# A change to a kernel

A Trainium2 kernel in raw Bass. Each change is traced through the code before it is run; then its result is given, and at the end why.

## The inputs

From the reference program:

~~~python
kernel_name = 'mk_vit_tower_cls_d2_tok_img256_r4_68784e'
~~~

The reference program's inputs, by name, type and shape:

~~~text
x: float32 [128, 1, 96, 96]
cls_tok: float32 [1, 1, 64]
L0_tok_W: float32 [7, 64]
L0_tok_b: float32 [64]
L0_attn_base_phases: float32 [2048, 64]
L0_attn_Wk1: float32 [64, 64]
L0_attn_bk1: float32 [64]
L0_attn_Wk2: float32 [64, 32]
L0_attn_bk2: float32 [32]
L0_attn_Wq1: float32 [64, 64]
L0_attn_bq1: float32 [64]
L0_attn_Wq2: float32 [64, 32]
L0_attn_bq2: float32 [32]
L0_attn_Wvc: float32 [64, 64]
L0_attn_bvc: float32 [64]
L0_attn_Wvp: float32 [64, 64]
L0_attn_bvp: float32 [64]
L0_attn_Wg1: float32 [64, 16]
L0_attn_bg1: float32 [16]
L0_attn_Wg2: float32 [16, 2]
L0_attn_bg2: float32 [2]
L0_attn_ln_g: float32 [64]
L0_attn_ln_b: float32 [64]
L0_attn_Wo: float32 [64, 64]
L0_attn_bo: float32 [64]
L0_ffn_Wg: float32 [8, 64]
L0_ffn_bg: float32 [8]
L0_ffn_W1: float32 [8, 256, 64]
L0_ffn_b1: float32 [8, 256]
L0_ffn_W2: float32 [8, 64, 256]
L0_ffn_b2: float32 [8, 64]
L1_attn_nu_log: float32 [64]
L1_attn_theta_log: float32 [64]
L1_attn_gamma_log: float32 [64]
L1_attn_B_re: float32 [64, 64]
L1_attn_B_im: float32 [64, 64]
L1_attn_C_re: float32 [64, 64]
L1_attn_C_im: float32 [64, 64]
L1_ffn_ln1_w: float32 [64]
L1_ffn_ln2_w: float32 [64]
L1_ffn_wq: float32 [64, 64]
L1_ffn_wk: float32 [32, 64]
L1_ffn_wv: float32 [32, 64]
L1_ffn_wo: float32 [64, 64]
L1_ffn_router_w: float32 [8, 64]
L1_ffn_w1: float32 [8, 170, 64]
L1_ffn_w2: float32 [8, 64, 170]
L1_ffn_w3: float32 [8, 170, 64]
~~~

## The kernel

This version passes the check below. Parts that the changes do not touch are left out, as marked.

~~~python
import numpy as np
import concourse.bass as bass
from concourse import mybir
from contextlib import ExitStack
F32 = mybir.dt.float32
F32R = mybir.dt.float32r
ALU = mybir.AluOpType
ACT = mybir.ActivationFunctionType
AX = mybir.AxisListType
B = 128
D = 64
L = 65
T = 5
NT = L // T
TOK = T * B
HALF = TOK // 2
E = 8
BG = 8
NBG = B // BG
IMG = 96
GRID = 8
# ... lines 22 to 25 left out
def need(eng, sem, value):
    if not isinstance(value, int) or value > 0:
        eng.wait_ge(sem, value)
def take_waits(eng, taken):
    eng.sem_inc(taken, 1)
class Room:
# ... lines 32 to 34 left out
    def sb(self, name, shape, dt=F32):
        return self.ctx.enter_context(self.nc.sbuf_tensor(f"{self.phase}_{name}", shape, dt))
    def ps(self, name, rows, cols):
        banks = -(-cols // 512)
        return self.ctx.enter_context(self.nc.psum_tensor(f"{self.phase}_{name}", [rows, banks * 512], F32))
    def sems(self, names):
        new = [self.nc.alloc_semaphore(f"{self.phase}_{n}") for n in names.split()]
        self.mine += new
        return new
# ... lines 44 to 48 left out
        self.eng, self.sem, self.total, self.k, self.i, self.per = eng, sem, 0, 0, 0, 0
# ... lines 50 to 53 left out
        self.total, self.i, self.k, self.per = self.total + steps * self.per, 0, 0, 0
    def leave_straight(self):
        assert not self.per
        self.total, self.k = self.total + self.k, 0
# ... lines 58 to 69 left out
    chain.link(dve.tensor_reduce(mean, src, axis=AX.X, op=ALU.add))
# ... lines 71 to 73 left out
    chain.link(dve.tensor_reduce(var, sq, axis=AX.X, op=ALU.add))
# ... lines 75 to 89 left out
NH, HD = 4, 16
# ... lines 91 to 97 left out
def columns(widths):
    out, at = {}, 0
# ... lines 100 to 103 left out
def tokenizer(nc, x, dram_early, dram_middle, dram_late, early, middle, late, h, minus_half, nT):
    NR = 32
    CI = 8
    NBUF = 4
    ROUNDS = B // (NBUF * 2 * CI)
    ec, _ = columns(EARLY)
    with ExitStack() as ctx:
        def sb(name, shape, dt=F32):
            return ctx.enter_context(nc.sbuf_tensor(name, shape, dt))
        def sem(name):
            return ctx.enter_context(nc.semaphore(name))
# ... lines 115 to 117 left out
        psY = [ctx.enter_context(nc.psum_tensor(f"ps_rows{k}", [IMG, CI, NR], F32)) for k in range(2)]
# ... lines 119 to 124 left out
        cols_mm, cols_out, tok_mm, tok_out, cls_out, half_set, blank, ones = (
            sem(n) for n in ("cols_mm", "cols_out", "tok_mm", "tok_out", "cls_out", "half_set", "blank", "ones"))
        with nc.Block() as block:
            @block.sync
            def _(sp):
                sp.dma_start(early[:, ec["rowsT"]], dram_early[:, ec["rowsT"]]).then_inc(rows_in, 16)
                def load(n, k):
                    for rows in rows_mm:
                        need(sp, rows, (n - 1) * NBUF + k + 1)
                    at = (n * NBUF + k) * 2 * CI
# ... lines 135 to 210 left out
        sb = Room(nc, ctx, "attention0").sb
# ... lines 212 to 219 left out
def project0(nc, early, c, h, n_all, minus_half, nT, phi, gate_diff):
    with ExitStack() as ctx:
        room = Room(nc, ctx, "project0")
        sb, ps = room.sb, room.ps
# ... lines 224 to 235 left out
        act_taken, = room.sems("act_taken")
# ... lines 237 to 265 left out
                def step(g, ahead):
                    relu(g)
                    if ahead:
                        norm(g + 2)
                    phase(g)
# ... lines 271 to 292 left out
                def step(g, more):
                    act.wait_ge(p_A, g + 1)
                    need(act, p_B, g)
                    act.activation(tanh1[:, :], psA[:, 0:TOK], ACT.Tanh).then_inc(p_tanh1, 1)
                    if more:
                        keep_norm(g + 1)
                    act.wait_ge(p_B, g + 1)
                    need(act, p_abs, g)
                    act.activation(tanh2[:, :], psB[:, 0:TOK], ACT.Tanh, bias=early[:, c["bkq2"]]).then_inc(p_tanh2, 1)
# ... lines 302 to 348 left out
                def step(g, more):
                    gates_first_layer(g)
                    if more:
                        transposes(g + 1)
                    second_layer(g)
                    gates_second_layer(g, more)
                    if more:
                        first_layer(g + 1)
# ... lines 357 to 372 left out
def content0(nc, early, c, nT, phi, gate_diff, gates, cs, cs_diag):
    HB = BG // 2
    with ExitStack() as ctx:
        room = Room(nc, ctx, "content0")
        sb, ps = room.sb, room.ps
        kf, qf = sb("key_feat", [128, BG, L]), sb("query_feat", [128, BG, L])
        nTb = sb("nT_batches", [128, BG, L])
        val, score = sb("values", [128, BG, D]), sb("scores", [128, BG, L])
        ang, turns = sb("ang", [128, L]), sb("turns", [128, L])
        cs_norm, th = sb("cs_norm", [128, L]), sb("gate_tanh", [B, L])
        psV, psS, psO = ps("psV", L, BG * D), ps("psS", L, 1024), ps("psO", D, 1024)
        psV = psV[:, :].rearrange("s (b d) -> s b d", d=D)
        psS = psS[:, :].rearrange("s (k n) -> s k n", k=2)
        psO = psO[:, :].rearrange("d (k n) -> d k n", k=2)
        (c_blank, c_step, c_feat, c_nTb, c_V, c_val, c_S, c_score, c_O, c_out, c_ang, c_cs, c_tanh, c_tab) = room.sems(
            "blank step feat nTb V val S score O out ang cs tanh tab")
        def batches(t, i, rows=slice(0, 64)):
            return t[rows, :].rearrange("p (t b) -> p t b", b=B)[:, :, bass.ds(i * BG, BG)]
        with nc.Block() as block:
# ... lines 392 to 398 left out
            def _(act):
# ... lines 400 to 407 left out
                def values(i):
                    act.wait_ge(c_V, i + 1)
                    need(act, c_O, i)
                    act.copy(val[0:L, :, :], psV[:, :, :]).then_inc(c_val, 1)
# ... lines 412 to 420 left out
            def _(pe):
                def values(i):
                    pe.wait_ge(c_nTb, i + 1)
                    need(pe, c_val, i)
                    for b in range(BG):
                        last = pe.matmul(psV[:, b, :], nTb[:, b, :], early[:, c["wvc"]], start=True, stop=True)
                    last.then_inc(c_V, 1)
                def scores(i):
                    pe.wait_ge(c_feat, i * 2 + 2)
                    need(pe, c_score, i * 2)
                    for b in range(BG):
                        last = pe.matmul(psS[:, b // HB, (b % HB) * L:(b % HB + 1) * L], kf[:, b, :], qf[:, b, :],
                                         start=True, stop=True)
                    last.then_inc(c_S, 1)
# ... lines 435 to 451 left out
            def _(dve):
# ... lines 453 to 461 left out
                dve.tensor_tensor(cs_diag[:, :, :], early[:, c["stack2"]].unsqueeze(1).to_broadcast([128, L, D]),
                                  cs_norm[:, :].unsqueeze(2).to_broadcast([128, L, D]), ALU.mult).then_inc(c_tab, 1)
                def take_norm(i):
                    need(dve, c_V, i)
                    dve.tensor_copy(nTb[:, :, :].rearrange("p b t -> p t b"), batches(nT, i, slice(0, 128))).then_inc(c_nTb, 1)
# ... lines 467 to 474 left out
                def keep_outputs(i):
                    dve.wait_ge(c_O, i + 1)
                    for k in range(2):
                        out = phi[0:64, :].rearrange("p (t b) -> p b t", b=B)[:, bass.ds(i * BG + k * HB, HB), :]
                        last = dve.tensor_copy(out, psO[:, k, 0:HB * L].rearrange("s (b t) -> s b t", t=L))
                    last.then_inc(c_out, 1)
# ... lines 481 to 490 left out
def combine0(nc, early, c, h, n_all, minus_half, nT, content, gates, cs, cs_diag):
    with ExitStack() as ctx:
        room = Room(nc, ctx, "combine0")
        sb, ps = room.sb, room.ps
# ... lines 495 to 500 left out
        psP, psN = ps("psP", 128, TOK), ps("psN", 64, TOK)
        psQ, psC, psW = (ps(name, B, T * D)[:, 0:T * D].rearrange("b (t d) -> b t d", d=D)
                         for name in ("psQ", "psC", "psW"))
        (m_step, m_ones, m_P, m_z, m_Q, m_ct, m_C, m_pos, m_con, m_rstd_asked, m_rstd, m_normed, m_N, m_NT,
         m_W, m_sum, m_h, m_taken) = room.sems(
             "step ones P z Q ct C pos con rstd_asked rstd normed N NT W sum h taken")
        act_taken, = room.sems("act_taken")
        with nc.Block() as block:
# ... lines 509 to 514 left out
            def _(dve):
                chain = Chain(dve, m_step)
                def sums(g):
                    dve.wait_ge(m_P, g + 1)
                    need(dve, m_Q, g)
                    for t in range(T):
                        ins = dve.scalar_tensor_tensor(z[:, t, :], psP[:, t * B:(t + 1) * B],
# ... lines 522 to 525 left out
                        else:
                            ins.then_inc(m_z, 1)
# ... lines 528 to 543 left out
                def residual(g):
# ... lines 545 to 547 left out
                    dve.tensor_tensor(mix2[:, :, :], psW[:, :, :], n_all[:, tile, :], ALU.add).then_inc(m_sum, 1)
                    dve.wait_ge(m_sum, g + 1)
                    dve.tensor_tensor(h[:, tile, :], h[:, tile, :], mix2[:, :, :], ALU.add).then_inc(m_h, 1)
# ... lines 551 to 570 left out
            def _(act):
                def content_tile(g):
                    need(act, m_C, g)
                    take_waits(act, act_taken)
                    act.copy(ct[:, :], content[:, bass.ds(g * TOK, TOK)]).then_inc(m_ct, 1)
                def transposed_norm(g):
                    act.wait_ge(m_N, g + 1)
                    need(act, m_W, g)
                    act.activation(normedT[0:D, :], psN[:, 0:TOK], ACT.Identity, bias=early[0:D, c["lnb"]],
                                   scale=early[0:D, c["lng"]]).then_inc(m_NT, 1)
# ... lines 581 to 589 left out
            def _(pe):
# ... lines 591 to 597 left out
                def streams(g):
# ... lines 599 to 601 left out
                    take_waits(pe, m_taken)
# ... lines 603 to 610 left out
                def projection(g):
                    pe.wait_ge(m_normed, g + 1)
                    need(pe, m_NT, g)
                    take_waits(pe, m_taken)
# ... lines 615 to 636 left out
    for at, (values, place, top) in enumerate(((val, first, m1), (left, second, m2))):
        over = lambda x: x.unsqueeze(2).to_broadcast([B, T, E])
        yield from chain.spread(dve.tensor_reduce(top, values, axis=AX.X, op=ALU.max))
        yield from chain.spread(dve.tensor_tensor(eq, values, over(top), ALU.is_equal))
        yield from chain.spread(dve.tensor_tensor(ranked, eq, descend, ALU.mult))
        yield from chain.spread(dve.tensor_reduce(best, ranked, axis=AX.X, op=ALU.max))
# ... lines 643 to 646 left out
def over_bodies(eng, body, chain=None, per=0):
# ... lines 648 to 665 left out
def moe(nc, layer, late, early, src, resid, out, minus_half):
# ... lines 667 to 676 left out
    col_of, piece_ends, at = {}, [], 0
# ... lines 678 to 697 left out
        for half in range(2):
# ... lines 699 to 705 left out
    with ExitStack() as ctx:
        room = Room(nc, ctx, f"moe{layer}")
        sb, ps = room.sb, room.ps
# ... lines 709 to 723 left out
        MBANKS = 2 - layer
        psM = ps("psM", 128, MBANKS * 512)
        LOGITS_AT = TOK if layer == 0 else 128
        logits_ps = psM[:, LOGITS_AT:LOGITS_AT + 2 * T * E].rearrange("b (t x e) -> b t e x", x=2, e=E)
        (step, w_hi_set, w_lo_set, rstd_asked, rstd, n_set, hi_set, lo_set, T_mm, nTr_set, L_mm,
         L_read, exp_asked, exp_set, routed, up_mm, gate_mm, hid_act, hid_dve, down_mm, y_out, out_mm, scaled_set,
         summed, added, stored, pool_step, act_taken) = room.sems(
# ... lines 731 to 735 left out
        def wait_evicted(eng, g, u):
# ... lines 737 to 740 left out
        def wait_ring(eng, g, u):
# ... lines 742 to 760 left out
        with nc.Block() as block:
            @block.gpsimd
            def _(pool):
# ... lines 764 to 766 left out
                def add_up(g):
                    for t in range(T):
                        pool.wait_ge(scaled_set, g * T + (t + 1))
                        chain.link(pool.tensor_tensor(sum4[:, t, :], scaled[:, t, 0:4 * D], scaled[:, t, 4 * D:8 * D], ALU.add))
                        pool.sem_inc(summed, 1)
# ... lines 772 to 774 left out
                    pool.tensor_tensor(tile, tile, sum1[:, :, :], ALU.add).then_inc(added, 1)
# ... lines 776 to 788 left out
            def _(sp):
                if layer == 1:
                    with sp.Fori(0, NT) as g:
                        sp.wait_ge(added, g + 1)
                        sp.dma_start(out[:, bass.ds(g * T, T), :], resid[:, bass.ds(g * T, T), :]).then_inc(stored, 16)
                    sp.wait_ge(stored, 16 * NT)
            @block.scalar
            def _(act):
# ... lines 797 to 803 left out
                def high_parts(g):
                    act.wait_ge(n_set, g + 1)
                    need(act, T_mm, g * len(TURNS))
                    act.copy(split[:, :, 0:D].bitcast(F32R), nrm[:, :, :]).then_inc(hi_set, 1)
                def keep_transposed(g, slot, part):
                    t0, t1 = TURNS[part]
                    act.wait_ge(T_mm, g * len(TURNS) + (part + 1))
                    take_waits(act, act_taken)
                    act.copy(nTr[slot][:, t0 * B:t1 * B], psM[:, 0:(t1 - t0) * B]).then_inc(nTr_set, 1)
                def exponentials(g):
                    act.wait_ge(exp_asked, g + 1)
                    if layer == 0:
                        act.activation(tiny["ex"][:, :], tiny["diff"][:, :], ACT.Exp).then_inc(exp_set, 1)
                    else:
                        act.activation(small["prob"][:, :, :], small["d"][:, :, :], ACT.Tanh, scale=0.5).then_inc(exp_set, 1)
                def read_y(g, slot, p):
# ... lines 820 to 823 left out
                    if layer == 0:
                        ins = act.activation(dst, psY, ACT.Identity, bias=late[:, c["b2"]][:, p:p + 1])
                    else:
                        ins = act.copy(dst, psY)
                    ins.then_inc(y_out, 1)
# ... lines 829 to 866 left out
            def _(dve):
                chain = Chain(dve, step)
                def norm(g):
# ... lines 870 to 878 left out
                    dve.tensor_scalar(var, var, 1.0 / D, EPS_LN if layer == 0 else EPS_RMS, ALU.mult, ALU.add).then_inc(rstd_asked, 1)
# ... lines 880 to 886 left out
                    dve.tensor_tensor(split[:, :, D:], nrm[:, :, :], split[:, :, 0:D], ALU.subtract).then_inc(lo_set, 1)
# ... lines 888 to 893 left out
                def ask_routing(g):
                    dve.wait_ge(L_mm, g + 1)
                    dve.tensor_reduce(S["val"], logits_ps, axis=AX.X, op=ALU.add).then_inc(L_read, 1)
                    yield
                    dve.wait_ge(L_read, g + 1)
                    if layer == 0:
                        yield from chain.spread(dve.tensor_tensor(S["val"], S["val"],
                                                                  late[:, c["gbias0"]].unsqueeze(1).to_broadcast([B, T, E]), ALU.add))
                        yield from top_two(dve, chain, S["val"], (S["eq"], S["ranked"], S["left"], V["best"], S["first"],
                                           S["second"], V["m1"], V["m2"]), descend, 3e38)
                        dve.tensor_tensor(V["diff"], V["m2"], V["m1"], ALU.subtract).then_inc(exp_asked, 1)
# ... lines 905 to 909 left out
                def end_routing(g):
                    dst = weights[:, bass.ds(g * T, T), :]
                    if layer == 0:
                        dve.wait_ge(exp_set, g + 1)
# ... lines 914 to 918 left out
                        dve.tensor_tensor(dst, S["first"], S["second"], ALU.add).then_inc(routed, 1)
                    else:
# ... lines 921 to 930 left out
                        dve.wait_ge(exp_set, g + 1)
                        yield from chain.spread(dve.tensor_scalar(S["val"], S["prob"], -1.0, 1.0, ALU.mult, ALU.add))
                        yield from chain.spread(dve.reciprocal(S["eq"], S["val"]))
                        yield from chain.spread(dve.scalar_tensor_tensor(S["val"], S["prob"], 1.0, S["eq"], ALU.add, ALU.mult))
# ... lines 935 to 951 left out
                def evict(g, u):
# ... lines 953 to 958 left out
                    elif on_dve[u]:
# ... lines 960 to 962 left out
                        dve.tensor_scalar(hid[hid_of[u]][:, :], psU[u % 4][:, 0:HALF], late[:, c["b1"]][:, k:k + 1],
                                          0.0, ALU.add, ALU.max).then_inc(hid_dve, 1)
# ... lines 965 to 985 left out
                for n, end in enumerate(piece_ends + [NUP + E]):
# ... lines 987 to 992 left out
                    if layer == 0:
                        dve.tensor_tensor(dst, late[:, src_cols], high.bitcast(F32), ALU.subtract).then_inc(w_lo_set, 1)
                    else:
                        dve.scalar_tensor_tensor(dst, late[:, src_cols], late[:, c["ln2"]], high.bitcast(F32),
                                                 ALU.mult, ALU.subtract).then_inc(w_lo_set, 1)
# ... lines 998 to 1008 left out
            def _(pe):
# ... lines 1010 to 1020 left out
                def logits(g, slot):
                    pe.wait_ge(nTr_set, (g + 1) * len(TURNS))
                    need(pe, scaled_set, (g - 1) * T)
                    for t in range(T):
                        at = LOGITS_AT + t * 2 * E
                        last = pe.matmul(psM[:, at:at + 2 * E], nTr[slot][:, t * B:(t + 1) * B], w_gate[:, :], start=True, stop=True)
                    last.then_inc(L_mm, 1)
                def up(g, slot, u, first_tile=False):
                    p, half, chunk = units[u]
                    moving = nTr[slot][:, half * HALF:(half + 1) * HALF]
                    if u == 0 or layer == 1 and half == 1 and units[u - 1][1] == 0:
                        pe.wait_ge(nTr_set, g * len(TURNS) + (half + 1 if layer == 1 else 1))
# ... lines 1033 to 1060 left out
                def token_major(g, slot, t):
# ... lines 1062 to 1064 left out
                    for p in range(PAIRS):
                        at = 512 * (t % MBANKS) + p * 128
# ... lines 1067 to 1099 left out
def recurrence(nc, late, early, h, minus_half):
    c, ec = columns(LATE)[0], columns(EARLY)[0]
    with ExitStack() as ctx:
        room = Room(nc, ctx, "recur")
        sb, ps = room.sb, room.ps
# ... lines 1105 to 1108 left out
        n_tile, nT = sb("n_tile", [B, T, D]), sb("nT", [128, L * B])
# ... lines 1110 to 1112 left out
        psS = [ps(f"psS{k}", 128, B) for k in range(2)]
        (step, exps, ang_set, trig_set, tables, rstd_asked, rstd, n_set, T_mm, nT_set, S_mm, s_set, Y_mm, added, taken, blank) = \
            room.sems("step exps ang_set trig_set tables rstd_asked rstd n_set T_mm nT_set S_mm s_set Y_mm added taken blank")
        ident = early[:, ec["ident"]]
        with nc.Block() as block:
            @block.gpsimd
            def _(pool):
                pool.memset(in_w[64:, :], 0.0).then_inc(blank, 1)
                for g in range(NT):
                    pool.memset(nT[64:, g * TOK:(g + 1) * TOK], 0.0).then_inc(blank, 1)
# ... lines 1123 to 1126 left out
            def _(act):
                act.activation(modulus[:, :], late[:, c["nu"]], ACT.Exp).then_inc(exps, 1)
                act.wait_ge(exps, 1)
                act.activation(modulus[:, :], modulus[:, :], ACT.Exp, scale=-1.0).then_inc(exps, 1)
                act.activation(theta[:, :], late[:, c["theta"]], ACT.Exp).then_inc(exps, 1)
                act.activation(in_w[0:64, :], late[0:64, c["gamma"]], ACT.Exp).then_inc(exps, 1)
                act.wait_ge(ang_set, 1)
                act.activation(trig[:, :], ang[:, :], ACT.Sin).then_inc(trig_set, 1)
                with act.Fori(0, NT) as g:
                    for t in range(T):
                        act.wait_ge(S_mm, g * T + (t + 1))
                        act.copy(s[:, t, :], psS[t % 2][:, 0:B]).then_inc(s_set, 1)
            @block.tensor
            def _(pe):
                def transposes(g):
                    pe.wait_ge(n_set, g + 1)
                    need(pe, nT_set, g)
                    take_waits(pe, taken)
# ... lines 1145 to 1149 left out
                def states(g, more):
# ... lines 1151 to 1153 left out
                    take_waits(pe, taken)
                    enter(g, 0)
                    for t in range(T):
                        need(pe, s_set, g * T + t)
                        pe.matmul(psS[t % 2][:, 0:B], lam[:, :], s[:, (t - 1) % T, :], start=False, stop=True).then_inc(S_mm, 1)
# ... lines 1159 to 1176 left out
            def _(dve):
# ... lines 1178 to 1185 left out
                def keep_transposed(g):
                    dve.wait_ge(T_mm, g + 1)
                    dve.tensor_copy(tiles(nT, g)[0:D, :], psT[:, 0:TOK]).then_inc(nT_set, 1)
                def residual(g):
                    dve.wait_ge(Y_mm, g + 1)
                    tile = h[:, bass.ds(g * T, T), :].rearrange("b t d -> b (t d)")
                    dve.tensor_tensor(tile, tile, psY[:, 0:T * D], ALU.add).then_inc(added, 1)
# ... lines 1193 to 1202 left out
                chain.link(dve.tensor_tensor(trig[:, :], trig[:, :], modulus[:, 0:1].to_broadcast([128, 2]), ALU.mult))
                chain.link(dve.tensor_scalar(lam_part[:, :], late[:, c["rotJ"]], trig[:, 0:1], None, ALU.mult))
                dve.scalar_tensor_tensor(lam[:, :], ident, trig[:, 1:2], lam_part[:, :], ALU.mult, ALU.add).then_inc(tables, 1)
# ... lines 1206 to 1212 left out
                with dve.Fori(0, NT - 2) as g:
# ... lines 1214 to 1220 left out
def attention1(nc, late, early, h, x, minus_half):
    with ExitStack() as ctx:
        sb = Room(nc, ctx, "attention1").sb
        nT, qx, kx = sb("nT", [128, L * B]), sb("queries", [128, L * B]), sb("keys", [128, L * B])
        project1(nc, late, early, h, x, minus_half, nT, qx, kx)
        heads1(nc, late, early, nT, qx, kx)
        output1(nc, late, h, x, nT)
def project1(nc, late, early, h, x, minus_half, nT, qx, kx):
    c, ec = columns(LATE)[0], columns(EARLY)[0]
    with ExitStack() as ctx:
        room = Room(nc, ctx, "project1")
        sb, ps = room.sb, room.ps
# ... lines 1233 to 1235 left out
        (step, rstd_asked, rstd, x_set, rms_asked, rms, n_set, T_mm, nT_set, Q_mm, q_set, K_mm, k_parts_set, F_mm, k_set, taken, blank) = \
            room.sems("step rstd_asked rstd x_set rms_asked rms n_set T_mm nT_set Q_mm q_set K_mm k_parts_set F_mm k_set taken blank")
        act_taken, = room.sems("act_taken")
        with nc.Block() as block:
            @block.gpsimd
            def _(pool):
                for g in range(NT):
                    need(pool, rms, g)
                    pool.memset(nT[D:, g * TOK:(g + 1) * TOK], 0.0).then_inc(blank, 1)
# ... lines 1245 to 1248 left out
            def _(dve):
                chain = Chain(dve, step)
                def norm(g, during_rstd=None, during_rms=None):
                    tile = bass.ds(g * T, T)
# ... lines 1253 to 1259 left out
                    chain.link(dve.tensor_reduce(stats2[:, 1, :], sq[:, :, :], axis=AX.X, op=ALU.add))
                    dve.tensor_scalar(stats2[:, 1, :], stats2[:, 1, :], 1.0 / D, EPS_RMS, ALU.mult, ALU.add).then_inc(rms_asked, 1)
# ... lines 1262 to 1266 left out
                def rotate(g, mm, src, table, dst, done):
# ... lines 1268 to 1270 left out
                    angles = late[:, c[table]][:, bass.ds(g * T, T)].unsqueeze(2).to_broadcast([128, T, B])
                    dve.tensor_tensor(dst.rearrange("p (t b) -> p t b", b=B),
                                      src[:, 0:TOK].rearrange("p (t b) -> p t b", b=B), angles, ALU.mult).then_inc(done, 1)
                def keys(g):
                    rotate(g, K_mm, psK, "ropek", k_parts[:, :], k_parts_set)
                def queries(g):
                    rotate(g, Q_mm, psQ, "ropeq", tiles(qx, g), q_set)
# ... lines 1278 to 1281 left out
                with dve.Fori(0, NT - 2) as g:
                    chain.enter(g, NORM_LINKS + 2)
                    norm(g + 2, lambda: keys(g), lambda: queries(g))
                chain.leave(NT - 2)
                for g in range(NT - 2, NT):
                    keys(g)
                    queries(g)
            @block.scalar
            def _(act):
                def transposed(g):
                    act.wait_ge(T_mm, g + 1)
                    take_waits(act, act_taken)
                    act.activation(tiles(nT, g)[0:D, :], psT[:, 0:TOK], ACT.Copy, scale=late[0:D, c["ln1"]]).then_inc(nT_set, 1)
                def folded(g):
                    act.wait_ge(F_mm, g + 1)
                    take_waits(act, act_taken)
                    act.copy(tiles(kx, g), psF[:, 0:TOK]).then_inc(k_set, 1)
                transposed(0)
                with act.Fori(0, NT - 1) as g:
                    transposed(g + 1)
                    folded(g)
                folded(NT - 1)
            @block.tensor
            def _(pe):
                def transposes(g):
                    pe.wait_ge(n_set, g + 1)
                    need(pe, nT_set, g)
                    take_waits(pe, taken)
                    for t in range(T):
                        last = pe.transpose(psT[:, t * B:(t + 1) * B], n_tile[:, t, :], early[:, ec["ident"]])
                    last.then_inc(T_mm, 1)
                def product(g, psum, w, read, done):
                    pe.wait_ge(nT_set, g + 1)
                    pe.wait_ge(blank, g + 1)
                    need(pe, read, g)
                    take_waits(pe, taken)
                    for at, n in pieces():
                        last = pe.matmul(psum[:, at:at + n], late[:, c[w]], nT[:, bass.ds(g * TOK + at, n)],
                                         start=True, stop=True)
                    last.then_inc(done, 1)
                def fold(g):
                    pe.wait_ge(k_parts_set, g + 1)
                    need(pe, k_set, g)
                    for at, n in pieces():
                        last = pe.matmul(psF[:, at:at + n], late[:, c["fold"]], k_parts[:, at:at + n], start=True, stop=True)
                    last.then_inc(F_mm, 1)
                def step(g, more):
                    product(g, psK, "wkx", k_parts_set, K_mm)
                    if more:
                        transposes(g + 1)
                    product(g, psQ, "wqx", q_set, Q_mm)
                    fold(g)
                transposes(0)
                with pe.Fori(0, NT - 1) as g:
                    step(g, True)
                step(NT - 1, False)
def heads1(nc, late, early, nT, qx, kx):
    c, ec = columns(LATE)[0], columns(EARLY)[0]
    BF16 = mybir.dt.bfloat16
    HL = NH * L
    TQ = L - 1
    QUAD = 4
    NQ = B // QUAD
    PER = BG // QUAD
# ... lines 1346 to 1527 stand in the diff
    c, _ = columns(LATE)
    with ExitStack() as ctx:
        room = Room(nc, ctx, "output1")
        y_tile = [room.sb(f"y_tile{k}", [128, TOK]) for k in range(2)]
        psW = [room.ps(f"psW{k}", B, T * D) for k in range(2)]
        staged, W_mm, x_set, h_set = room.sems("staged W_mm x_set h_set")
        act_taken, = room.sems("act_taken")
        def over_tiles(eng, step):
            step(0, 0)
            step(1, 1)
            with eng.Fori(1, NT // 2) as n:
                step(n * 2, 0)
                step(n * 2 + 1, 1)
            step(NT - 1, 0)
        with nc.Block() as block:
            @block.scalar
            def _(act):
                def stage(g, k):
                    need(act, W_mm, g - 1)
                    take_waits(act, act_taken)
                    act.copy(y_tile[k][:, :], tiles(yT, g)).then_inc(staged, 1)
                over_tiles(act, stage)
            @block.tensor
            def _(pe):
                def project(g, k):
                    pe.wait_ge(staged, g + 1)
                    need(pe, x_set, g - 1)
                    for t in range(T):
                        last = pe.matmul(psW[k][:, t * D:(t + 1) * D], y_tile[k][:, t * B:(t + 1) * B], late[:, c["wo1"]],
                                         start=True, stop=True)
                    last.then_inc(W_mm, 1)
                over_tiles(pe, project)
            @block.vector
            def _(dve):
                def residual(g, k):
                    dve.wait_ge(W_mm, g + 1)
                    xt, ht = (a[:, bass.ds(g * T, T), :].rearrange("b t d -> b (t d)") for a in (x, h))
                    dve.tensor_tensor(xt, xt, psW[k][:, 0:T * D], ALU.add).then_inc(x_set, 1)
                    dve.wait_ge(x_set, g + 1)
                    dve.tensor_tensor(ht, ht, xt, ALU.add).then_inc(h_set, 1)
                over_tiles(dve, residual)
def program(nc, x, early_d, middle_d, late_d, out, phases=99):
    with ExitStack() as ctx:
        def sb(name, shape, dt=F32):
            return ctx.enter_context(nc.sbuf_tensor(name, shape, dt))
        early = sb("early", [128, columns(EARLY)[1]])
        late = sb("late", [128, columns(LATE)[1]])
# ... lines 1575 to 1577 left out
        with nc.sbuf_tensor("middle", [128, columns(MIDDLE)[1]], F32) as middle:
            with nc.sbuf_tensor("attention0_nT", [128, L * B], F32) as nT:
                tokenizer(nc, x, early_d, middle_d, late_d, early, middle, late, h, minus_half, nT)
                if phases > 1:
                    attention0(nc, early, h, n_all, minus_half, nT)
# ... lines 1583 to 1590 left out
def resize_matrix(n):
    scale = n / GRID
    at = (np.arange(GRID) + 0.5) * scale - 0.5
    w = np.maximum(0.0, 1.0 - np.abs(at[:, None] - np.arange(n)[None, :]) / scale)
    return w / w.sum(axis=1, keepdims=True)
# ... lines 1596 to 1602 left out
def shape_constants():
# ... lines 1604 to 1606 left out
    rows = np.concatenate([m2 @ lo2 @ lo1, m2 @ hi2 @ lo1, m1 @ lo1, m1 @ hi1])
    t = np.arange(L)
    is_cos = (np.arange(128) % 64 < 32)[:, None]
    top = (np.arange(128) < 64)[:, None]
    row = np.arange(128)
    s, q = np.meshgrid(t, t, indexing="ij")
    inv = 1.0 / 10000.0 ** (np.arange(0, HD, 2, dtype=np.float32) / HD)
    emb = np.outer(t.astype(np.float32), inv.astype(np.float32))
    emb = np.concatenate([emb, emb], axis=1).T
    swap_sign = np.where(np.arange(HD) < HD // 2, -1.0, 1.0)[:, None]
    rope = np.tile(np.concatenate([np.cos(emb), np.sin(emb) * swap_sign]), (NH, 1))
    J = np.zeros((128, 128))
    J[row[64:], row[:64]], J[row[:64], row[64:]] = -1, 1
    return {
        "rowsT": rows.T, "ident": np.eye(128), "stack2": np.concatenate([np.eye(64)] * 2),
        "quarter": np.where(top, 0.25, 0.0), "half_pi": np.where(top, PI / 2, 0.0),
# ... lines 1623 to 1627 left out
        "c_sign": np.where(top, 1.0, -1.0), "rotJ": J,
        "fold": (row[:, None] // 32 == row[None] // 32) & (row[:, None] % HD == row[None] % HD),
# ... lines 1630 to 1632 left out
def packed(widths, parts):
    cols, total = columns(widths)
    out = np.zeros((128, total), np.float32)
    for name, at in cols.items():
        a = np.asarray(parts[name], np.float32)
        out[:a.shape[0], at] = a.reshape(a.shape[0], -1)
    return out
def laid_out(i):
# ... lines 1641 to 1680 left out
    swap = (np.arange(HD) + HD // 2) % HD
    for name, w, per in (("wqx", f["wq"], 1), ("wkx", f["wk"], 2)):
        cols = []
        for hd in range(NH):
            own = w[(hd // per) * HD:(hd // per + 1) * HD]
            cols += [own, own[swap]]
        p[name] = np.concatenate(cols).T
    p["wv"] = f["wv"].T
    p["wvh"], p["wo1"] = np.zeros((D, NH, 32), np.float32), np.zeros((NH, 32, D), np.float32)
    for hd in range(NH):
        p["wvh"][:, hd, 0:HD] = f["wv"][hd // 2 * HD:(hd // 2 + 1) * HD].T
# ... lines 1692 to 1717 left out
~~~

## The check

Each version is built for the chip and then run in the instruction-level simulator with its race detector on. The run must end, and the outputs must be finite and agree with the reference within bounds. A version can fail by a data race, a semaphore race, a deadlock, NaN or inf, wrong values, a read of memory that it has not written, or a refusal by the build. The simulator fills memory that was never written with NaN and refuses most reads of bytes that still belong to an earlier tile.

## Change 1, to the kernel above

~~~diff
--- before.py
+++ after.py
@@ -1346,182 +1346,156 @@
     with ExitStack() as ctx:
         room = Room(nc, ctx, "heads1")
         sb, ps = room.sb, room.ps
-        qb = [sb(f"queries_b{k}", [128, BG, TQ]) for k in range(2)]
         kb = [sb(f"keys_b{k}", [128, BG, NH, L]) for k in range(2)]
-        nTb = sb("nT_b", [128, BG, L])
         val = [sb(f"values{k}", [128, BG, 2, 32]) for k in range(2)]
-        ones = sb("ones", [128, 32])
-        prob = [sb(f"prob{k}", [128, 2, NH, L]) for k in range(2)]
+        prob = [sb(f"prob{k}", [128, 2 * NH, L]) for k in range(3)]
         probT = [sb(f"probT{k}", [128, 2, NH, 128]) for k in range(2)]
-        top = [sb(f"top{k}", [128, 2, NH]) for k in range(2)]
-        inv = [sb(f"inv{k}", [128, QUAD * TQ]) for k in range(2)]
+        top, total, inv = ([sb(f"{name}{k}", [128, 2 * NH]) for k in range(2)] for name in ("top", "total", "inv"))
         mask, unit = sb("mask", [128, NH, L], BF16), sb("unit", [128, TQ], BF16)
         psS = [ps(f"psS{k}", 128, 1024)[:, :].rearrange("t (b n) -> t b n", b=2)[:, :, 0:HL] for k in range(2)]
         psP = ps("psP", L, 1024)[:, :].rearrange("s (b n) -> s b n", b=2)
         psO, psV = ps("psO", 128, 512), ps("psV", L, 512)[:, 0:BG * 32]
-        (consts, zeroed, kb_set, qb_set, nTb_set, V_mm, val_set, S_mm, top_set, sub_set, exp_set, P_mm, pT_set, O_mm,
-         inv_set, y_set, first_mm, first_set, act_taken) = room.sems(
-            "consts zeroed kb_set qb_set nTb_set V_mm val_set S_mm top_set sub_set exp_set P_mm pT_set O_mm "
-            "inv_set y_set first_mm first_set act_taken")
-        def batches(t, i, rows, times):
-            return t[rows, :].rearrange("p (t b) -> p t b", b=B)[:, times, bass.ds(i * BG, BG)]
-        def over_steps(eng, step):
-            for q in range(4):
-                step(q, q // PER, q, True, q >= 1, q >= 2)
-            with eng.Fori(1, NQ // 4 - 1) as n:
-                for k in range(4):
-                    step(n * 4 + k, n * 2 + k // PER, k, True, True, True)
-            for q in range(NQ - 4, NQ):
-                step(q, q // PER, q % 4, True, True, True)
-            step(NQ, NBG, 0, False, True, True)
-            step(NQ + 1, NBG, 1, False, False, True)
+        (consts, zeroed, kb_set, V_mm, val_set, S_mm, top_set, sub_set, exp_set, total_set, inv_set, prob_set, P_mm, pT_set,
+         O_mm, y_set, first_mm, first_set) = room.sems(
+            "consts zeroed kb_set V_mm val_set S_mm top_set sub_set exp_set total_set inv_set prob_set P_mm pT_set "
+            "O_mm y_set first_mm first_set")
+        def by_token(t):
+            return t[:, :].rearrange("p (t b) -> p t b", b=B)
+        def over_keys(per_row):
+            return per_row.unsqueeze(2).to_broadcast([128, per_row.shape[1], L])
         with nc.Block() as block:
             @block.gpsimd
             def _(pool):
-                def keys(i, k):
+                def keys(i):
                     need(pool, S_mm, (i - 1) * PER)
                     for hd in range(NH):
                         rows = slice(32 * hd, 32 * hd + 32)
-                        ins = pool.tensor_copy(kb[k][rows, :, hd, :].rearrange("p b t -> p t b"),
-                                               batches(kx, i, rows, slice(0, L)))
+                        ins = pool.tensor_copy(kb[i % 2][rows, :, hd, :].rearrange("p b t -> p t b"),
+                                               by_token(kx)[rows, :, i * BG:(i + 1) * BG])
                     ins.then_inc(kb_set, 1)
                     pool.wait_ge(kb_set, i + 1)
-                for k in range(2):
-                    pool.memset(kb[k][:, :, :, :], 0.0).then_inc(zeroed, 1)
-                    pool.wait_ge(zeroed, k + 1)
-                    keys(k, k)
-                with pool.Fori(1, NBG // 2) as n:
-                    keys(n * 2, 0)
-                    keys(n * 2 + 1, 1)
+                for i in range(NBG):
+                    if i < 2:
+                        pool.memset(kb[i][:, :, :, :], 0.0).then_inc(zeroed, 1)
+                        pool.wait_ge(zeroed, i + 1)
+                    keys(i)
             @block.tensor
             def _(pe):
-                def scores(q, i, k):
-                    group = k // PER
-                    if k % PER == 0:
-                        pe.wait_ge(qb_set, i + 1)
-                        pe.wait_ge(kb_set, i + 1)
+                def scores(q):
+                    i = q // PER
+                    pe.wait_ge(kb_set, i + 1)
                     need(pe, sub_set, q - 1)
                     for pair in range(2):
                         for j in range(2):
-                            pe.matmul(psS[k % 2][64 * j:64 * j + 64, pair, :], unit[:, :],
+                            pe.matmul(psS[q % 2][64 * j:64 * j + 64, pair, :], unit[:, :],
                                       mask[:, :, :].rearrange("t h s -> t (h s)"), start=True, stop=False)
                         for j in range(2):
-                            b = QUAD * (k % PER) + 2 * pair + j
-                            last = pe.matmul(psS[k % 2][64 * j:64 * j + 64, pair, :], qb[group][:, b, :],
-                                             kb[group][:, b, :, :].rearrange("p h s -> p (h s)"), start=False, stop=True)
+                            b = QUAD * q + 2 * pair + j
+                            last = pe.matmul(psS[q % 2][64 * j:64 * j + 64, pair, :], by_token(qx)[:, 1:, b],
+                                             kb[i % 2][:, b % BG, :, :].rearrange("p h s -> p (h s)"), start=False, stop=True)
                     last.then_inc(S_mm, 1)
-                def turn(q, k):
-                    pe.wait_ge(exp_set, q + 1)
+                def turn(q):
+                    pe.wait_ge(prob_set, q + 1)
                     need(pe, pT_set, q * 2)
                     for pair in range(2):
                         for hd in range(NH):
-                            last = pe.transpose(psP[:, pair, hd * 128:(hd + 1) * 128], prob[k % 2][:, pair, hd, :],
+                            last = pe.transpose(psP[:, pair, hd * 128:(hd + 1) * 128], prob[q % 3][:, pair * NH + hd, :],
                                                 early[:, ec["ident"]])
                         last.then_inc(P_mm, 1)
-                def values(q, i, k):
-                    group = k // PER
-                    if k % PER == 0:
-                        pe.wait_ge(val_set, i + 1)
-                    need(pe, y_set, q)
+                def values(q):
+                    i = q // PER
+                    pe.wait_ge(val_set, i + 1)
+                    need(pe, y_set, q - 1)
                     for pair in range(2):
                         pe.wait_ge(pT_set, q * 2 + (pair + 1))
                         for j in range(2):
                             b = 2 * pair + j
+                            at = (q % 2) * QUAD * TQ + b * TQ
                             for hd in range(NH):
-                                pe.matmul(psO[32 * hd:32 * hd + 32, b * TQ:(b + 1) * TQ],
-                                          val[group][:, QUAD * (k % PER) + b, hd // 2, :],
-                                          probT[k % 2][:, pair, hd, j * TQ:(j + 1) * TQ], start=True, stop=True)
-                        for hd in range(NH):
-                            last = pe.matmul(psO[32 * hd:32 * hd + 32, 256 + pair * 128:256 + (pair + 1) * 128], ones[:, :],
-                                             probT[k % 2][:, pair, hd, :], start=True, stop=True)
+                                last = pe.matmul(psO[32 * hd:32 * hd + 32, at:at + TQ],
+                                                 val[i % 2][:, QUAD * (q % PER) + b, hd // 2, :],
+                                                 probT[q % 2][:, pair, hd, j * TQ:(j + 1) * TQ], start=True, stop=True)
                     last.then_inc(O_mm, 1)
-                def values_projected(i, k):
-                    pe.wait_ge(nTb_set, i + 1)
+                def values_projected(i):
                     need(pe, val_set, i)
                     for b in range(BG):
-                        last = pe.matmul(psV[:, b * 32:(b + 1) * 32], nTb[:, b, :], late[:, c["wv"]], start=True, stop=True)
+                        last = pe.matmul(psV[:, b * 32:(b + 1) * 32], by_token(nT)[:, :, i * BG + b], late[:, c["wv"]],
+                                         start=True, stop=True)
                     last.then_inc(V_mm, 1)
-                def step(q, i, k, new, turned, summed):
-                    if new:
-                        scores(q, i, k)
-                    if turned:
-                        turn(q - 1, (k - 1) % 4)
-                    if new and k % PER == 1:
-                        values_projected(i, k // PER)
-                    if summed:
-                        values(q - 2, i - 1, (k - 2) % 4)
-                pe.wait_ge(consts, 7)
-                over_steps(pe, step)
+                pe.wait_ge(consts, 6)
+                for q in range(NQ + 3):
+                    if q < NQ:
+                        scores(q)
+                    if 2 <= q < NQ + 2:
+                        turn(q - 2)
+                    if q < NQ and q % PER == 0:
+                        values_projected(q // PER)
+                    if q >= 3:
+                        values(q - 3)
                 pe.wait_ge(y_set, NQ)
                 pe.matmul(psO[:, 0:B], late[:, c["wvh"]], nT[:, 0:B], start=True, stop=True).then_inc(first_mm, 1)
             @block.vector
             def _(dve):
                 dve.tensor_copy(mask[:, :, :], late[:, c["mask1"]].unsqueeze(1).to_broadcast([128, NH, L])).then_inc(consts, 1)
                 dve.tensor_copy(unit[:, :], early[:, ec["ident"]][:, 0:TQ]).then_inc(consts, 1)
-                dve.memset(ones[:, :], 1.0).then_inc(consts, 1)
                 for k in range(2):
                     dve.memset(val[k][:, :, :, :], 0.0).then_inc(consts, 1)
                     dve.memset(probT[k][64:, :, :, :], 0.0).then_inc(consts, 1)
-                def less_maximum(q, k):
+                def less_maximum(q):
                     dve.wait_ge(S_mm, q + 1)
-                    view = psS[k % 2].rearrange("t b (h s) -> t b h s", s=L)
-                    need(dve, P_mm, (q - 1) * 2)
-                    dve.tensor_reduce(top[k % 2][:, :, :], view, axis=AX.X, op=ALU.max).then_inc(top_set, 1)
+                    view = psS[q % 2].rearrange("t b (h s) -> t b h s", s=L)
+                    need(dve, P_mm, (q - 2) * 2)
+                    dve.tensor_reduce(top[q % 2][:, :].rearrange("t (b h) -> t b h", b=2), view, axis=AX.X,
+                                      op=ALU.max).then_inc(top_set, 1)
                     dve.wait_ge(top_set, q + 1)
                     for pair in range(2):
-                        ins = dve.tensor_tensor(prob[k % 2][:, pair, :, :], view[:, pair],
-                                                top[k % 2][:, pair, :].unsqueeze(2).to_broadcast([128, NH, L]), ALU.subtract)
+                        heads = slice(pair * NH, (pair + 1) * NH)
+                        ins = dve.tensor_tensor(prob[q % 3][:, heads, :], view[:, pair], over_keys(top[q % 2][:, heads]),
+                                                ALU.subtract)
                     ins.then_inc(sub_set, 1)
-                def divide(q, k):
-                    dve.wait_ge(O_mm, q + 1)
-                    dve.reciprocal(inv[k % 2][:, :], psO[:, 256:]).then_inc(inv_set, 1)
+                def normalise(q):
+                    dve.wait_ge(exp_set, q + 1)
+                    dve.tensor_reduce(total[q % 2][:, :], prob[q % 3][:, :, :], axis=AX.X, op=ALU.add).then_inc(total_set, 1)
+                    dve.wait_ge(total_set, q + 1)
+                    dve.reciprocal(inv[q % 2][:, :], total[q % 2][:, :]).then_inc(inv_set, 1)
                     dve.wait_ge(inv_set, q + 1)
-                    into = nT[:, :].rearrange("p (t b) -> p b t", b=B)[:, bass.ds(q * QUAD, QUAD), 1:]
-                    dve.tensor_tensor(into, psO[:, 0:256].rearrange("p (b t) -> p b t", t=TQ),
-                                      inv[k % 2][:, :].rearrange("p (b t) -> p b t", t=TQ), ALU.mult).then_inc(y_set, 1)
-                def step(q, i, k, new, turned, summed):
-                    if new:
-                        less_maximum(q, k)
-                    if summed:
-                        divide(q - 2, (k - 2) % 4)
-                over_steps(dve, step)
+                    dve.tensor_tensor(prob[q % 3][:, :, :], prob[q % 3][:, :, :], over_keys(inv[q % 2][:, :]),
+                                      ALU.mult).then_inc(prob_set, 1)
+                for q in range(NQ + 1):
+                    if q < NQ:
+                        less_maximum(q)
+                    if q >= 1:
+                        normalise(q - 1)
             @block.scalar
             def _(act):
-                def transposed_norm(i, k):
-                    need(act, V_mm, i)
-                    take_waits(act, act_taken)
-                    act.copy(nTb[:, :, :].rearrange("p b t -> p t b"), batches(nT, i, slice(0, 128), slice(0, L))).then_inc(nTb_set, 1)
-                def queries(i, k):
-                    need(act, S_mm, (i - 1) * PER)
-                    take_waits(act, act_taken)
-                    act.copy(qb[k][:, :, :].rearrange("p b t -> p t b"), batches(qx, i, slice(0, 128), slice(1, L))).then_inc(qb_set, 1)
-                def keep_values(i, k):
+                def keep_values(i):
                     act.wait_ge(V_mm, i + 1)
                     need(act, O_mm, (i - 1) * PER)
-                    act.copy(val[k][0:L, :, :, 0:HD].rearrange("s b g d -> s (b g) d"),
+                    act.copy(val[i % 2][0:L, :, :, 0:HD].rearrange("s b g d -> s (b g) d"),
                              psV.rearrange("s (n d) -> s n d", d=HD)).then_inc(val_set, 1)
-                def exponential(q, k):
+                def exponential(q):
                     act.wait_ge(sub_set, q + 1)
-                    act.activation(prob[k % 2][:, :, :, :], prob[k % 2][:, :, :, :], ACT.Exp).then_inc(exp_set, 1)
-                def keep_turned(q, k):
+                    act.activation(prob[q % 3][:, :, :], prob[q % 3][:, :, :], ACT.Exp).then_inc(exp_set, 1)
+                def keep_turned(q):
                     need(act, O_mm, q - 1)
                     for pair in range(2):
                         act.wait_ge(P_mm, q * 2 + (pair + 1))
-                        act.copy(probT[k % 2][0:L, pair, :, :].rearrange("s h t -> s (h t)"), psP[:, pair, :]).then_inc(pT_set, 1)
-                def step(q, i, k, new, turned, summed):
-                    if new and k % PER == 0:
-                        transposed_norm(i, k // PER)
-                    if new and k % PER == 1 and not (isinstance(i, int) and i + 1 == NBG):
-                        queries(i + 1, 1 - k // PER)
-                    if turned:
-                        keep_turned(q - 1, (k - 1) % 4)
-                    if new:
-                        exponential(q, k)
-                    if new and k % PER == 1:
-                        keep_values(i, k // PER)
-                act.wait_ge(consts, 7)
-                queries(0, 0)
-                over_steps(act, step)
+                        act.copy(probT[q % 2][0:L, pair, :, :].rearrange("s h t -> s (h t)"), psP[:, pair, :]).then_inc(pT_set, 1)
+                def keep_outputs(q):
+                    act.wait_ge(O_mm, q + 1)
+                    into = nT[:, :].rearrange("p (t b) -> p b t", b=B)[:, q * QUAD:(q + 1) * QUAD, 1:]
+                    half = psO[:, (q % 2) * QUAD * TQ:(q % 2 + 1) * QUAD * TQ]
+                    act.copy(into, half.rearrange("p (b t) -> p b t", t=TQ)).then_inc(y_set, 1)
+                act.wait_ge(consts, 6)
+                for q in range(NQ + 4):
+                    if 2 <= q < NQ + 2:
+                        keep_turned(q - 2)
+                    if q < NQ:
+                        exponential(q)
+                        if q % PER == 0:
+                            keep_values(q // PER)
+                    if q >= 4:
+                        keep_outputs(q - 4)
                 act.wait_ge(first_mm, 1)
                 act.copy(nT[:, 0:B], psO[:, 0:B]).then_inc(first_set, 1)
 def output1(nc, late, h, x, yT):
~~~

### Trace

1. Hunks in order.
 - Buffers: `qb`, `nTb` and `ones` go. `prob` becomes three slots of [128, 8, 65], and `total` is new. `inv` shrinks to [128, 8] and `top` is flattened.
 - Semaphores: `qb_set`, `nTb_set` and `act_taken` go; `total_set` and `prob_set` come.
 - Loops: `over_steps` and every `Fori` become Python loops.
 - Pool: `keys(i)` uses static slices.
 - PE: `scores` reads `qx` directly and `values_projected` reads `nT` directly. `turn` waits on `prob_set` and lags by 2. `values` lags by 3, writes half `q % 2` of `psO`, and needs `y_set` at q-1 rather than q.
 - DVE: `divide` becomes `normalise`, which works on `prob` before the transpose.
 - ACT: `transposed_norm` and `queries` go; `keep_outputs` copies `psO` into `nT`.

2. Sizes. NQ = 32, PER = 2, NBG = 16, TQ = 64, HL = 260. PSUM: `psS` 2×2 banks, `psP` 2, `psO` 1, `psV` 1, eight in all, as before. SBUF shrinks: the third `prob` slot adds 2080 B per partition, while `nTb` alone frees 2080 B and the two `qb` free 4096 B.

3. Constants. The DVE increments `consts` for mask, unit, and two memsets for each of two k, six in all. PE and ACT both do `wait_ge(consts, 6)`. The removed `ones` has no remaining reader.

4. Are the new operands legal? `by_token(qx)[:, 1:, b]` is [128, 64] with step 128 elements: partitions on dim 0, one free dim. It multiplies [128, 260] into rows 64j..64j+63. `by_token(nT)[:, :, i*BG+b]` is [128, 65], giving 65 rows of `psV`. Both are SBUF operands. `normalise` touches only SBUF, and `keep_outputs` is ScalarE reading PSUM, which is permitted.

5. The `queries` and `transposed_norm` waits guarded only the removed copies. Could `keep_outputs` overwrite `nT` values that projection still needs? Batches of group i are overwritten only after `O_mm` for a q in group i. Those `values` waited on `val_set` i+1, which follows `V_mm` i+1. Token 0 is left alone (`1:`) until the final copy. Closed by `pe.wait_ge(val_set, i + 1)`.

6. `prob` with three slots. `less_maximum(3)` writes slot 0 and needs `P_mm` ≥ 2, so both pairs of `turn(0)` are done. At q = 31, `P_mm` ≥ 58 means `turn(28)`, and slot 31%3 = 1 equals 28%3 = 1. Within one q the chain is `sub_set`, then `exp_set`, then `total_set`, `inv_set` and `prob_set`, each waited on before the next reader. Each same-engine DVE read after a write has its wait, as the Trainium skill demands for consecutive VectorE operations.

7. Arithmetic. Each [row, head] is summed over 65 keys and scaled before the transpose. Row 64j+t of pair p is batch 2p+j, and `turn` picks `pair * NH + hd`. `values` takes columns j*64..j*64+63. This equals dividing afterwards. The unused upper halves of `val` remain zero.

8. `probT` and `val`. `keep_turned(q)` needs `O_mm` q-1, so `values(q-2)` has finished with that slot. `keep_values(i)` needs `O_mm` 2i-2, so the last values of group i-2 (q = 2i-3) are done. `kb`: `keys(i)` needs `S_mm` 2i-2, the end of scores for group i-2. These three distances hold.

9. Deadlock, by trips.
 - First: scores 0 and 1 need only keys. At PE trip 2, `scores(2)` needs `sub_set` 1, then `turn(0)` needs `prob_set` 1, which comes from DVE trip 1 and ACT trip 0.
 - Middle, trip 10: `turn(8)` needs `prob_set` 9 (DVE trip 9) and `pT_set` 16 (`keep_turned(7)`, ACT trip 9, fed by PE trip 9). `values(7)` needs `y_set` 6, from `keep_outputs(5)` at ACT trip 9. ACT trip 10 runs `keep_values(5)`, needing `V_mm` 6 (PE trip 10, ahead of its values) and `O_mm` 8 (`values(7)`, also PE trip 10). Nothing in that trip waits for something later.
 - Last: `values(31)` at trip 34 needs `y_set` 30, from `keep_outputs(29)` at ACT trip 33. `keep_outputs(31)` at ACT trip 35 gives 32, which meets `wait_ge(y_set, NQ)`.

10. Now `psO`. It is `ps("psO", 128, 512)`: 512 fp32 columns, exactly one 2 KiB bank. `at = (q % 2) * QUAD * TQ + b * TQ` gives columns 0..255 for even q and 256..511 for odd q. By bytes, `values(q)` reuses the half of q-2 after `y_set` ≥ q-1, meaning `keep_outputs(q-2)` has completed. The bytes are safe.

11. Is the bank safe? The Trainium skill's PSUM page says TensorE writing and ScalarE reading one bank in the same quadrant collide even at disjoint columns. The four `hd` matmuls cover all four quadrants, and `keep_outputs` reads all 128 partitions. So `values(q)` must be ordered against `keep_outputs(q-1)`.

12. Test with q = 7. `values(7)` waits for `y_set` ≥ 6, that is `keep_outputs(5)`, and for `pT_set` 15 and 16 from `keep_turned(7)` at ACT trip 9. `keep_outputs(6)` is issued at ACT trip 10 and waits only for `O_mm` ≥ 7, from `values(6)`. Before it, ACT trip 10 runs `keep_turned(8)`, `exponential(10)` and `keep_values(5)`. With `O_mm` 8 that last one happens to order `values(7)` ahead of `keep_outputs(6)`, so this q closes.

13. The guard exists only on even ACT trips. Take `values(8)` against `keep_outputs(7)` at ACT trip 11. `11 % PER` is 1, so there is no `keep_values`. `keep_turned(9)` needs `O_mm` 8 (`values(7)`) and `P_mm` 20 from `turn(9)`, which PE trip 11 issues ahead of `values(8)`. `exponential(11)` needs `scores(11)`, also ahead of it. `keep_outputs(7)` needs `O_mm` 8. None of these waits for `values(8)`. In the other direction, `values(8)` needs `y_set` 7 (`keep_outputs(6)`), `pT_set` 18 and `val_set` 5, none of them after `keep_outputs(7)`. The pair is unordered.

14. Can they overlap in time? `values(8)` is 16 matmuls issued right after `turn(9)`. ACT meanwhile does two copies and perhaps an exponential, then reads the bank. The earliest such pair is `values(2)` with `keep_outputs(1)` at ACT trip 5, where likewise no `keep_values` runs. The removed `need(pe, y_set, q)` was what had kept the whole bank serial.

15. Other banks. `psP` pairs lie in separate banks, and `turn` needs `pT_set` q*2. `psS[q % 2]` waits on `sub_set`. `psV` waits on `val_set`. All are serial.

16. Weighing: values, slots, constants and progress hold. The one fault is the unordered PE write and ACT read of the single `psO` bank on every even q from 2. It is present in the dependence graph on every schedule, though the bytes are disjoint. The forecast is a PSUM bank conflict, with the remaining doubt whether disjoint halves of one bank are reported.

Verdict before the run: it fails with a data race (chance of passing: 23 in 100).

### Result

The version failed with a data race.

~~~text
PsumBankConflict: PSUM bank conflict (core 0): Activation READ(heads1_psO) and the earlier PE WRITE(heads1_psO) both use PSUM bank 6, partitions 0-31, and nothing orders them: the earlier instruction is PE instruction #3212 and engine Activation is only synchronized with PE instructions through #3199.
Prior Instruction I-5016 :  PE Matmult out=[dt.float32@heads1_psO_set+192:[[512, 32], [1, 64]]] in=[dt.float32@heads1_probT0_set+576:[[1024, 128], [1, 64]], dt.float32@heads1_values1_set+192:[[512, 128], [1, 32]]] start_tensor_calc=True stop_tensor_calc=True tile_size=(128, 32) tile_position=(0, 0) 
Current Instruction I-6691 : ACT TensorCopy wait:S[heads1_O_mm]>=2 out=[dt.float32@attention1_nT_set+132:[[8320, 128], [1, 4], [128, 64]]] in=[dt.float32@heads1_psO_set+256:[[512, 128], [1, 256]]]  update:S[heads1_y_set]++1
~~~

## Trying a fix

Steps 13 and 14 found this: the ACT copy waiting for `heads1_O_mm` ≥ 2 is `keep_outputs(1)`, reading columns 256..511. The PE write at column 192, from `probT0` and `values1`, is `values(2)`. Both use bank 6, partitions 0-31; ACT is synchronized only through PE #3199, before #3212.

~~~diff
--- before.py
+++ after.py
@@ -1406,5 +1406,5 @@
                     i = q // PER
                     pe.wait_ge(val_set, i + 1)
-                    need(pe, y_set, q - 1)
+                    need(pe, y_set, q)
                     for pair in range(2):
                         pe.wait_ge(pT_set, q * 2 + (pair + 1))
@@ -1489,4 +1489,6 @@
                 act.wait_ge(consts, 6)
                 for q in range(NQ + 4):
+                    if q >= 4:
+                        keep_outputs(q - 4)
                     if 2 <= q < NQ + 2:
                         keep_turned(q - 2)
@@ -1495,6 +1497,4 @@
                         if q % PER == 0:
                             keep_values(q // PER)
-                    if q >= 4:
-                        keep_outputs(q - 4)
                 act.wait_ge(first_mm, 1)
                 act.copy(nT[:, 0:B], psO[:, 0:B]).then_inc(first_set, 1)
~~~

`values(q)` now waits for `keep_outputs(q-1)`, so the bank is serial. With the old ACT order this would deadlock: at trip 6 `keep_values(3)` needs `O_mm` 4 from `values(3)`, which needs `y_set` 3 from the later `keep_outputs(2)`. Moved first, that copy needs only `values(2)` of PE trip 5. The last trips also close: `values(31)` follows `keep_outputs(30)`. A hidden second fault, such as the direct strided operands or `inv` reuse, remains possible but unlikely. Chance of passing: 88 in 100.

The patched version passed the check.

The run confirms that the wait and the moved copy together pass; neither hunk was run alone, and the patched version was not run on a chip. The patch cures the fault. It gives up the overlap of `values(q)` with `keep_outputs(q-1)`, so the two halves of `psO` no longer buy any. The forecast's "at trip 6" is late: the old order would already block at trip 4, `keep_values(2)` needing `O_mm` 2.

## Why change 1 failed

The rule is the Trainium skill's, on its PSUM page: two engines that access one bank and quadrant must be ordered, disjoint columns included. Before the change `need(pe, y_set, q)` made each `values(q)` wait for the previous reader of `psO`; q - 1 suits two buffers in separate banks, not halves of one. A chip would be harmed whenever the accesses overlap: `PSUM_COLLISION`, wrong reads.

The trace in hindsight. The forecast was right. Step 13 decided it, and step 14 named the reported pair, `values(2)` with `keep_outputs(1)`.

Step 16 is incomplete: "on every even q from 2". Odd q 29 and 31 are unordered too. At ACT trips 32 and 34 `q < NQ` fails, so no `keep_values` runs. At trip 32 `keep_turned(30)` asks `O_mm` 29, from `values(28)`, and `P_mm` from `turn(30)`, which is issued ahead of `values(29)`. At trip 34 `keep_turned` does not run either. For the same reason step 13's "guard exists only on even ACT trips" holds for even trips from 4 to 30. In the patched version the wait orders these pairs as well.

The open doubt, whether disjoint halves of one bank are reported, is settled: they are.

To carry over. When a change relaxes a wait over a PSUM bank, for example after splitting the bank into halves, check by bank and quadrant that any two accesses by different engines stay ordered, whichever columns they touch, including trips where an incidental wait is skipped.
